# A change to a kernel

A Trainium2 kernel in raw Bass. Each change is traced through the code before it is run; then its result is given, and at the end why.

## The inputs

From the reference program:

~~~python
kernel_name = 'mk_xattn_ffn_d1_seqx_r4_db1f3e'
~~~

The reference program's inputs, by name, type and shape:

~~~text
x: float32 [32, 112, 512]
ctx_2048: float32 [32, 375, 512]
L0_xattn_q_w: float32 [512, 512]
L0_xattn_q_b: float32 [512]
L0_xattn_k_w: float32 [512, 512]
L0_xattn_k_b: float32 [512]
L0_xattn_v_w: float32 [512, 512]
L0_xattn_v_b: float32 [512]
L0_xattn_k_img_w: float32 [512, 512]
L0_xattn_k_img_b: float32 [512]
L0_xattn_v_img_w: float32 [512, 512]
L0_xattn_v_img_b: float32 [512]
L0_xattn_o_w: float32 [512, 512]
L0_xattn_o_b: float32 [512]
L0_xattn_norm_q_w: float32 [512]
L0_xattn_norm_k_w: float32 [512]
L0_xattn_norm_k_img_w: float32 [512]
L0_ffn_w_router: float32 [512]
L0_ffn_wq: float32 [512, 2048]
L0_ffn_bq: float32 [2048]
L0_ffn_wk: float32 [512, 1024]
L0_ffn_bk: float32 [1024]
L0_ffn_wv: float32 [512, 1024]
L0_ffn_bv: float32 [1024]
L0_ffn_wo: float32 [2048, 512]
L0_ffn_w_gate: float32 [512, 2048]
L0_ffn_w_up: float32 [512, 2048]
L0_ffn_w_down: float32 [2048, 512]
L0_ffn_ln1_w: float32 [512]
L0_ffn_ln2_w: float32 [512]
~~~

## The kernel

This version passes the check below. Parts that the changes do not touch are left out, as marked.

~~~python
from contextlib import ExitStack
import concourse.bass as bass
from concourse import mybir
ACT = mybir.ActivationFunctionType
ALU = mybir.AluOpType
AX = mybir.AxisListType
F32 = mybir.dt.float32
F32R = mybir.dt.float32r
BF16 = mybir.dt.bfloat16
B, L, D = 32, 112, 512
IMG, CTX = 257, 375
TXT = CTX - IMG
NH, HD = 16, 32
P = 128
KC = D // P
GH = P // HD
# ... lines 17 to 20 left out
CHUNK_C = TXT + 1
CTXC = TXT + IMG_MAIN
TOK_ROWS = (L, TXT, P, P)
KEY_AT = (None, 0, TAIL + 1, TAIL + 1 + P)
# ... lines 25 to 27 left out
CTX_PARTS = (slice(0, TXT), slice(TXT, CTXC))
CHUNKS = [(0, CHUNK_C), (CHUNK_C, P), (CHUNK_C + P, P)]
TOPK = max(1, int(L * 0.125))
S = B * TOPK
NC = S // L
BPC = B // NC
FH, FKV, FD = 16, 8, 128
FF = 2048
# ... lines 36 to 38 left out
LAG = 3
WARM = 16
MASKED = -1e30
FAR = 1000.0
# ... lines 43 to 48 stand in the diff
VALUE_TILES = [(half, c) for half in range(2) for c in range(EARLY)] + [(half, EARLY) for half in range(2)]
def build(nc, t, out):
    with ExitStack() as ctx:
        def sb(name, shape, dt=F32):
            return ctx.enter_context(nc.sbuf_tensor(name, shape, dt))
        def sem(name):
            return ctx.enter_context(nc.semaphore(name))
        ps = ctx.enter_context(nc.psum_tensor("ps", [P, 8, 512], F32))
        bank0, bank1 = ps[:, 0, :], ps[:, 1, :]
# ... lines 58 to 60 left out
        ident = sb("ident", [P, P])
# ... lines 62 to 67 left out
        later = sb("later", [L, L], BF16)
        slot_far = sb("slot_far", [L, TOPK])
        token_no = sb("token_no", [L, 1])
        token_base = sb("token_base", [L, NC])
        tok = sb("tok", [L, NC], mybir.dt.int32)
# ... lines 73 to 80 left out
        def p1(name, shape, dt=F32):
            return phase1.enter_context(nc.sbuf_tensor(name, shape, dt))
# ... lines 83 to 95 left out
        ctx_raw = p1("ctx_raw", [P, KC, CTXC])
        ctx_hi = p1("ctx_hi", [P, KC, CTXC], F32R)
        ctx_lo = p1("ctx_lo", [P, KC, CTXC], F32R)
# ... lines 99 to 103 left out
        normed_last = under_qT.enter_context(nc.sbuf_tensor("normed_last", [L, D], F32))
# ... lines 105 to 112 left out
        def qp(name, shape, dt=F32):
            return q_phase.enter_context(nc.sbuf_tensor(name, shape, dt))
# ... lines 115 to 125 left out
        v_txt = p1("v_txt", [CHUNK_C, D])
# ... lines 127 to 134 left out
        xh = p1("xh", [L, 2, D])
# ... lines 136 to 142 left out
        v_tail = xh[0:B, 0]
# ... lines 144 to 146 left out
        ones_last = p1("ones_last", [CHUNK_C, HD])
        ones_all = p1("ones_all", [P, HD])
        top = [p1(f"top{e}", [L, P]) for e in range(2)]
        topT = [p1(f"topT{e}", [P, L], F32R) for e in range(2)]
        prob_img = p1("prob_img", [P, 2, GH * L])
        nq_row = prob_img[:].rearrange("p a n -> p (a n)")[:, 0:D]
        prob = p1("prob", [P, 2, 3, GH * L])
        prob_flat = prob[:].rearrange("p a c n -> p (a c n)")
# ... lines 155 to 158 left out
        equal = p1("equal", [L, L])[:]
        chosen = p1("chosen", [L, B], BF16)
# ... lines 161 to 166 stand in the diff
        raw_weights.close()
        over_v_img = ExitStack()
        over_v_img.enter_context(nc.sbuf_tensor("ring_front", [P, 6 * FF], F32))
        x_last = over_v_img.enter_context(nc.sbuf_tensor("x_last", [L, D], F32))
        over_v_img.close()
# ... lines 172 to 193 left out
        hT_lo = over_normed.enter_context(nc.sbuf_tensor("hT_lo", [P, KC, S], F32R))
# ... lines 195 to 215 left out
        mlp.enter_context(nc.sbuf_tensor("mlp_gap", [P, FH * S - 10 * S - 4 * D], F32))
        gate_up_hi = mlp.enter_context(nc.sbuf_tensor("gate_up_hi", [P, 3, 2, KC, P], F32R))
# ... lines 218 to 221 left out
        mid_sq = over_vals.enter_context(nc.sbuf_tensor("mid_sq", [P, KC, S], F32))
        over_vals.close()
# ... lines 224 to 228 left out
        neg_top = sb("neg_top", [L, NC])
        prob_sum = sb("prob_sum", [L, NC])
# ... lines 231 to 236 stand in the diff
        over_cos_k.close()
        cos_k = sb("cos_k", [P, S])
# ... lines 239 to 242 left out
        consts_zeroed, consts_ready = sem("consts_zeroed"), sem("consts_ready")
# ... lines 244 to 247 left out
        pro_full, pro_done, vtail_stored = sem("pro_full"), sem("pro_done"), sem("vtail_stored")
        ctx_loaded, ctx_hi_done, ctx_lo_done = sem("ctx_loaded"), sem("ctx_hi_done"), sem("ctx_lo_done")
# ... lines 250 to 256 left out
        b0_full, b0_done, b1_full, b1_done = sem("b0_full"), sem("b0_done"), sem("b1_full"), sem("b1_done")
# ... lines 258 to 262 left out
        norms_loaded, out_rows_loaded = sem("norms_loaded"), sem("out_rows_loaded")
# ... lines 264 to 266 left out
        top_full, topT_ready, pick_loaded, pick_ready = sem("top_full"), sem("topT_ready"), sem("pick_loaded"), sem("pick_ready")
        st_full, exp_done, img_summed, tail_added = sem("st_full"), sem("exp_done"), sem("img_summed"), sem("tail_added")
        pv_full, norm_step, pv_done = sem("pv_full"), sem("norm_step"), sem("pv_done")
        oT_hi_done, oT_lo_done, xres_loaded, xres_ready = sem("oT_hi_done"), sem("oT_lo_done"), sem("xres_loaded"), sem("xres_ready")
# ... lines 271 to 273 left out
        xh_stored, out_stored, score_turned = sem("xh_stored"), sem("out_stored"), sem("score_turned")
# ... lines 275 to 277 left out
        rank_step, rank_done, chosen_ready, before_full, hot_ready = sem("rank_step"), sem("rank_done"), sem("chosen_ready"), sem("before_full"), sem("hot_ready")
        tok_full, tok_ready, rope_full, rope_ready = sem("tok_full"), sem("tok_ready"), sem("rope_full"), sem("rope_ready")
# ... lines 280 to 297 left out
        down_hi_done, down_lo_done, down_step = sem("down_hi_done"), sem("down_lo_done"), sem("down_step")
        m_hi_done, m_lo_done = sem("m_hi_done"), sem("m_lo_done")
# ... lines 300 to 323 stand in the diff
            return w[:, :, cols], lo[:, :, cols], head_hi[:, t_ % 4]
        def rotated_half(t_):
            return rows4[:, t_ % 4] if t_ < NHEAD - AMONG else rotated[:, t_ % 2]
        @block.sync
        def _(sp):
# ... lines 329 to 346 left out
            def load_tail(n):
                sp.dma_start(v_last[TXT:TXT + 1, :], vtail_dram[bass.ds(n, 1)]).then_inc(vtail_loaded, 16)
            def store(p):
                sp.wait_ge(h_ready, p + 1)
                sp.dma_start(xh_dram.rearrange("(b l) d -> b l d", b=B)[bass.ds(p, 1)].rearrange("o l d -> l (o d)"),
                             xh[:].rearrange("l a d -> l (a d)")).then_inc(xh_stored, 16)
                sp.wait_ge(out_ready, p + 1)
                sp.dma_start(out[bass.ds(p, 1)].rearrange("o l d -> l (o d)"), out_sb[:]).then_inc(out_stored, 16)
            def pre():
# ... lines 356 to 400 left out
                sp.wait_ge(ctx_lo_done, 2)
# ... lines 402 to 404 left out
                sp.wait_ge(pro_done, 2)
                sp.dma_start(vtail_dram, v_tail).then_inc(vtail_stored, 16)
# ... lines 407 to 426 stand in the diff
                sp.dma_start(bv_row[:], t["bv"].partition_broadcast(L)).then_inc(fvec_loaded, 16)
                for c in range(EARLY):
                    sp.wait_ge(gathered[c], 16)
                sp.dma_start(wk, t["wk"].rearrange("(c p) n -> p c n", p=P)).then_inc(ring_loaded[1], 16)
                store(p)
            over_batches(sp, pre, body, last)
            store(B - 1)
            sp.wait_ge(xh_stored, 16 * B)
# ... lines 435 to 446 left out
            for e in range(4):
# ... lines 448 to 450 left out
                else:
                    sp.wait_ge(mid_full, KC)
# ... lines 453 to 462 stand in the diff
                nc.gpsimd.tensor_tensor(tile_var[:, col], tile_mv[:, t_, 1:2], ln_eps[:], ALU.add).then_inc(ln1_fixed, 1)
                pool.wait_ge(ln1_fixed, 2 * t_ + 1)
# ... lines 465 to 468 left out
            def normalise_h(p):
# ... lines 470 to 475 left out
                nc.gpsimd.tensor_scalar(ln2_shift[:], ln2_mv[:, 0:1], ln2_rstd[:], -1.0, ALU.mult, ALU.mult).then_inc(ln2_fixed, 1)
                pool.wait_ge(ln2_fixed, 3 * p + 3)
                pool.sem_inc(passed, 1)
                nc.gpsimd.tensor_scalar(xh[:, 1], xh[:, 0], ln2_rstd[:], ln2_shift[:], ALU.mult, ALU.add).then_inc(h_ready, 1)
            def inverse_rms(n, k):
                pool.wait_ge(sq_done, 3 * n + k)
                nc.gpsimd.tensor_tensor(rstd1[:, k:k + 1], sq_sum[:, k:k + 1], neg_half[:], ALU.pow).then_inc(rms_inv, 1)
            def sum_image(i, g):
# ... lines 484 to 490 stand in the diff
            def residual(i):
                pool.wait_ge(xres_loaded, 16 * i + 16)
                nc.gpsimd.tensor_tensor(xh[:, 0], xh[:, 0], out_bias[:], ALU.add).then_inc(xres_ready, 1)
            def pre():
                nc.gpsimd.memset(ident[:], 0.0)
                nc.gpsimd.memset(later[:], 1.0).then_inc(consts_zeroed, 1)
                pool.wait_ge(consts_zeroed, 1)
                nc.gpsimd.affine_select(out=ident[:], in_=ident[:], compare_op=ALU.not_equal, fill=1.0, base=0,
# ... lines 499 to 539 left out
                nc.gpsimd.tensor_tensor(rstd1[0:B, 4:5], sq_sum[0:B, 4:5], rms_eps[0:B], ALU.add).then_inc(tail_step, 1)
# ... lines 541 to 544 left out
                pool.wait_ge(qp_full, NT)
                nc.gpsimd.memset(k_hi[:, :, NKEY - 1:NKEY].bitcast(F32), 0.0)
# ... lines 547 to 569 stand in the diff
            def token_roots(cols, turn):
                pool.wait_ge(sums_ready, cols.stop)
                nc.gpsimd.tensor_scalar(sums[:, cols], sums[:, cols], 1.0 / D, RMS_EPS, ALU.mult, ALU.add).then_inc(root_ready, 1)
                pool.wait_ge(root_ready, turn)
                nc.gpsimd.tensor_tensor(rstd[:, cols], sums[:, cols], neg_half[0:L].to_broadcast([L, cols.stop - cols.start]), ALU.pow).then_inc(rstd_ready, 1)
            def value_weights_lo(half, part):
# ... lines 576 to 591 stand in the diff
                pool.wait_ge(xres_loaded, 16 * i + 16)
                nc.gpsimd.tensor_tensor(x_last[:], x_last[:], out_bias[:], ALU.add).then_inc(xres_ready, 1)
# ... lines 594 to 596 left out
            over_batches(pool, pre, body, last)
# ... lines 598 to 655 left out
        def _(act):
            def split_ctx(n, part):
                cols = CTX_PARTS[part]
                if part == 0:
                    act.wait_ge(ctx_loaded, 16 * n + 16)
                nc.scalar.activation(ctx_hi[:, :, cols], ctx_raw[:, :, cols], ACT.Copy).then_inc(ctx_hi_done, 1)
# ... lines 662 to 679 left out
            def squares(n, k):
                rows = TOK_ROWS[k]
                _, done, _, slot = key_slot(n, k)
# ... lines 683 to 689 left out
            def split_kq(n):
                act.wait_ge(q_loaded, 16 * n + 16)
                nc.scalar.activation(q_hi[:], q_all[:], ACT.Copy)
                for k in range(1, 4):
                    rows = TOK_ROWS[k]
                    cols = slice(KEY_AT[k], KEY_AT[k] + rows)
                    k_turned = ps[:, 2 + k, 0:KC * rows].rearrange("p (c l) -> p c l", c=KC)
                    act.wait_ge(turned, 3 * n + k)
                    nc.scalar.activation(k_hi[:, :, cols], k_turned, ACT.Copy)
                    last = nc.scalar.activation(k_all[:, :, cols], k_turned, ACT.Copy)
# ... lines 700 to 713 stand in the diff
                dst = (v_a, v_b)[k]
                act.wait_ge(full, slot + 1)
                if not isinstance(n, int) or n:
# ... lines 717 to 724 stand in the diff
            def pre():
                def query_piece(c):
                    act.wait_ge(centred, c + 1)
                    nc.scalar.activation(w_hi["q"][:, c, :], stage[:, c // 2, D * (c % 2):D * (c % 2) + D], ACT.Copy).then_inc(piece_hi, 1)
# ... lines 729 to 737 left out
                for k in range(NT + 1):
# ... lines 739 to 757 left out
                    if k in (22, 24):
                        split_ctx(0, k // 2 - 11)
# ... lines 760 to 763 left out
                act.wait_ge(pro_done, 1)
                act.wait_ge(sq_done, 3)
# ... lines 766 to 792 stand in the diff
            def value_weights_hi(half):
                act.wait_ge(ring_loaded[0], 16)
                cols = slice(512 * half, 512 * half + 512)
                nc.scalar.activation(wv_hi[:, :, cols], wv[:, :, cols], ACT.Copy).then_inc(w_hi_done, 1)
            def token_squares(c):
                act.wait_ge(gathered[c], 16)
                if c:
                    act.wait_ge(sums_ready, c)
                nc.scalar.activation(tok_junk[:], xh_sel[:, c, 1], ACT.Square, accum_out=sums[:, c:c + 1]).then_inc(sums_ready, 1)
            def token_normed(c):
                nc.scalar.activation(normed[:, c], xh_sel[:, c, 1], ACT.Copy, scale=rstd[:, c:c + 1]).then_inc(normed_ready, 1)
            def hT_early(kc):
# ... lines 805 to 821 stand in the diff
                o_hi_part(i, 0)
                act.wait_ge(rstd_ready, 1)
                token_normed(0)
                exps(i, 3)
# ... lines 826 to 835 left out
            def weights_hi(t_):
# ... lines 837 to 841 left out
                w, _, hi = head_weights(t_)
# ... lines 843 to 940 left out
        def _(dve):
# ... lines 942 to 957 left out
            def add_bias(n, k):
                rows, bias = TOK_ROWS[k], (None, k_bias, ki_bias, ki_bias)[k]
                full, done, bank, slot = key_slot(n, k)
                dve.wait_ge(full, slot + 1)
                nc.vector.tensor_tensor(proj[0:rows, k - 1, 0:D], bank[0:rows], bias[0:rows], ALU.add).then_inc(done, 1)
            def scale_k(n, k):
                rows = TOK_ROWS[k]
                dve.wait_ge(rms_inv, 3 * n + k)
                nc.vector.scalar_tensor_tensor(proj[0:rows, k - 1, 0:D], proj[0:rows, k - 1, 0:D], rstd1[0:rows, k:k + 1],
                                               (w_txt if k == 1 else w_img)[0:rows], ALU.mult, ALU.mult).then_inc(scaled, 1)
            def tail_keys(n):
                dve.wait_ge(turned, 3 * n + 1)
                nc.vector.tensor_copy(k_hi[:, :, TAIL:TAIL + 1], k_tail[:, :, bass.ds(n, 1)])
                nc.vector.tensor_copy(k_all[:, :, TAIL:TAIL + 1], k_tail[:, :, bass.ds(n, 1)]).then_inc(k_tail_done, 1)
            def group_max(i, g):
                dve.wait_ge(s_full, 4 * i + g + 1)
                if g % 2 == 0:
                    dve.wait_ge(top_full, 2 * i - 1 + g // 2 if not isinstance(i, int) or i else 0)
                rows = top[g // 2][:].rearrange("l (j r) -> l j r", j=GH)
                nc.vector.tensor_reduce(rows[:, :, 2 * g], ps[0:L, 2:6, 0:TXT], AX.X, ALU.max)
                nc.vector.tensor_reduce(rows[:, :, 2 * g + 1], ps[0:L, 2:6, TAIL:CTX], AX.X, ALU.max).then_inc(s_done, 1)
# ... lines 979 to 985 stand in the diff
                bank = ps[:, 6 + g % 2, 0:4 * L].rearrange("p (k q) -> p k q", k=4)
                nc.vector.reciprocal(rec[:], bank[:, 2:4]).then_inc(norm_step, 1)
                dve.wait_ge(norm_step, 8 * i + 2 * g + 1)
                nc.vector.tensor_tensor(o_two[:], bank[:, 0:2], rec[:], ALU.mult).then_inc(norm_step, 1)
                dve.wait_ge(norm_step, 8 * i + 2 * g + 2)
                if g == 0 and (not isinstance(i, int) or i):
                    dve.wait_ge(oT_lo_done, i)
                nc.vector.scalar_tensor_tensor(oT[:, g], o_two[:, 0], v_bias[:, g:g + 1], o_two[:, 1], ALU.add, ALU.add).then_inc(pv_done, 1)
# ... lines 994 to 996 left out
            def add_residual(p):
                dve.wait_ge(b1_full, o_slot(p) + 1)
                dve.wait_ge(xres_ready, p + 1)
                nc.vector.tensor_tensor(xh[:, 0], bank1[0:L], xh[:, 0], ALU.add).then_inc(b1_done, 1)
            def ln2(p):
                dve.wait_ge(b1_done, o_slot(p) + 1)
                nc.vector.bn_stats(ln2_stats[:], xh[:, 0]).then_inc(ln2_step, 1)
                dve.wait_ge(ln2_step, 2 * p + 1)
                dve.sem_inc(passed, 1)
                nc.vector.bn_aggr(ln2_mv[:], ln2_stats[:]).then_inc(ln2_step, 1)
            def ranks(q):
                dve.wait_ge(score_turned, q + 1)
                score_row = ps[0:L, 7, 2 * L:3 * L]
                nc.vector.scalar_tensor_tensor(equal, score_row, score_now[:], later[:], ALU.is_equal, ALU.mult).then_inc(rank_step, 1)
                dve.wait_ge(rank_step, q + 1)
                nc.vector.scalar_tensor_tensor(equal, score_row, score_now[:], equal, ALU.is_ge, ALU.subtract,
                                               accum_out=rank[:, bass.ds(q, 1)]).then_inc(rank_done, 1)
            def score(p):
                dve.wait_ge(h_ready, p + 1)
                dve.wait_ge(out_stored, 16 * p + 16)
                nc.vector.scalar_tensor_tensor(score_junk[:], xh[:, 1], 1.0, wr[:], ALU.mult, ALU.mult,
                                               accum_out=score_now[:]).then_inc(score_ready, 1)
            def pre():
# ... lines 1020 to 1040 left out
                for k in range(1, NT):
# ... lines 1042 to 1055 left out
                    if k in (24, 26):
                        part, cols = k // 2 - 12, CTX_PARTS[k // 2 - 12]
                        dve.wait_ge(ctx_hi_done, part + 1)
                        nc.vector.tensor_tensor(ctx_lo[:, :, cols], ctx_raw[:, :, cols], ctx_hi[:, :, cols].bitcast(F32), ALU.subtract).then_inc(ctx_lo_done, 1)
                    if k == 22:
                        dve.wait_ge(vecs_loaded, 16)
                        nc.vector.tensor_tensor(v_bias[:], vecs[:, 0, :], vecs[:, 1, :], ALU.add).then_inc(vecs_ready, 1)
# ... lines 1063 to 1073 stand in the diff
                dve.wait_ge(tail_step, 3)
                nc.vector.scalar_tensor_tensor(tail_proj, tail_proj, sq_sum[0:B, 4:5], w_img[0:B], ALU.mult, ALU.mult).then_inc(tail_scaled, 1)
                dve.wait_ge(out_rows_loaded, 16 * 2)
# ... lines 1077 to 1080 left out
                dve.wait_ge(consts_ready, 3)
                tail_keys(0)
            def choose(rows, turn):
                dve.wait_ge(rank_done, rows.stop)
                nc.vector.tensor_scalar(chosen[:, rows], rank[:, rows], TOPK + 0.5, None, ALU.is_lt).then_inc(chosen_ready, 1)
# ... lines 1086 to 1139 stand in the diff
            def hT_rest(kc):
                at = FH + FKV + kc
# ... lines 1142 to 1157 stand in the diff
                normalise(i, 2)
                normalise(i, 3)
                o_rest_part(i, 2)
                o_rest_part(i, 3)
                dve.wait_ge(fvec_loaded, 16)
                dve.wait_ge(hT_full, KC)
                hT_rest(0)
                hT_rest(1)
# ... lines 1166 to 1321 left out
        def _(pe):
# ... lines 1323 to 1362 left out
            def keys(n, k):
                cols, w, rows = ((slice(0, TXT), "k", TXT), (slice(TXT, TXT + P), "k_img", P), (slice(TXT + P, CTXC), "k_img", P))[k]
                if k < 2:
                    pe.wait_ge(ctx_lo_done, 2 * n + k + 1)
                full, done, bank, slot = key_slot(n, k + 1)
                if not isinstance(n, int) or n or k == 2:
                    pe.wait_ge(done, slot)
                project(bank[0:rows], ctx_hi, ctx_lo, cols, w).then_inc(full, 1)
# ... lines 1371 to 1376 left out
            def values(n, k, chunks=range(KC)):
                cols, w, rows = ((slice(TXT, TXT + P), "v_img", P), (slice(TXT + P, CTXC), "v_img", P), (slice(0, TXT), "v", TXT))[k]
                full, done, bank, slot = value_slot(n, k)
                if 0 in chunks:
                    pe.wait_ge(done, slot)
                last = project(bank[0:rows], ctx_hi, ctx_lo, cols, w, chunks)
                if KC - 1 in chunks:
                    last.then_inc(full, 1)
            def output(i, chunks=range(KC)):
                if 0 in chunks:
                    pe.wait_ge(b1_done, o_slot(i))
                    pe.wait_ge(oT_lo_done, i + 1)
                made = project(bank1[0:L], oT_hi, oT_lo, slice(0, L), "o", chunks)
                if KC - 1 in chunks:
                    made.then_inc(b1_full, 1)
            def scores(i, g):
# ... lines 1393 to 1397 left out
                for j in range(GH):
                    head = slice(HD * j, HD * (j + 1))
                    last = nc.tensor.matmul(ps[0:L, 2 + j, 0:NKEY], q_hi[head, g, :], k_hi[head, g, :], start=True, stop=True)
                last.then_inc(s_full, 1)
            def turn_top(i, e):
# ... lines 1403 to 1409 stand in the diff
            def scores_T(i, g):
                if g == 0:
                    pe.wait_ge(s_done, 4 * i + 4)
                else:
                    pe.wait_ge(exp_done, 8 * i + 2 * g)
                if g % 2 == 0:
                    pe.wait_ge(topT_ready, 2 * i + 1 + g // 2)
                def products(c, stop):
                    at, rows = CHUNKS[c]
                    for j in range(GH):
                        head = slice(HD * j, HD * (j + 1))
                        made = nc.tensor.matmul(ps[0:rows, 2 + j, c * L:(c + 1) * L], k_all[head, g, at:at + rows], q_all[head, g, :],
# ... lines 1422 to 1427 left out
                for j in range(GH):
                    head = slice(HD * j, HD * (j + 1))
                    nc.tensor.matmul(ps[:, 2 + j, L:3 * L].rearrange("p (c q) -> p c q", c=2), pick_img[head, g, :],
                                     topT[g // 2][head, :].unsqueeze(1).to_broadcast([HD, 2, L]), start=True, stop=False)
                products(1, False)
                products(2, True).then_inc(st_full, 1)
            def weighted_values(i, g, n):
# ... lines 1435 to 1446 stand in the diff
                for slot, terms in sources:
                    for e, (left, right, rows) in enumerate(terms):
                        if slot == 2 and n is not None:
                            pe.wait_ge(tail_added, 4 * i + g + 1)
                        for j in range(GH):
                            h = GH * g + j
                            cols = slice(HD * h, HD * (h + 1)) if slot < 2 else slice(0, HD)
# ... lines 1454 to 1456 left out
            def pre():
                pe.wait_ge(consts_ready, 1)
                for _ in range(WARM):
                    nc.tensor.transpose(ps[:, 5, 0:P], ident[:], ident[:])
                weight_means()
                first_queries()
                for k in range(1, NT):
                    queries(k, 0)
                    if k >= 2:
                        turn_q(k - 2)
# ... lines 1467 to 1541 stand in the diff
                pe.wait_ge(oT_lo_done, i + g + 1)
                made = project(bank1[0:L], oT_hi, oT_lo, slice(0, L), "o", range(g, g + 1))
                if g == KC - 1:
                    made.then_inc(b1_full, 1)
# ... lines 1546 to 1569 stand in the diff
                weighted_values(i, 3, None)
                output_part(i, 0)
                output_part(i, 1)
                pe.wait_ge(normed_ready, EARLY)
                for kc in range(KC):
                    for c in range(EARLY):
                        made = nc.tensor.transpose(ps[:, 2 + kc, c * L:(c + 1) * L], normed[:, c, kc * P:(kc + 1) * P], ident[0:L, 0:L])
# ... lines 1577 to 1582 left out
            def value_tile(m, chunks=range(KC)):
# ... lines 1584 to 1588 left out
                cols, w_cols = slice(c * L, (c + 1) * L), slice(512 * half, 512 * half + 512)
# ... lines 1590 to 1799 left out
~~~

## The check

Each version is built for the chip and then run in the instruction-level simulator with its race detector on. The run must end, and the outputs must be finite and agree with the reference within bounds. A version can fail by a data race, a semaphore race, a deadlock, NaN or inf, wrong values, a read of memory that it has not written, or a refusal by the build. The simulator fills memory that was never written with NaN and refuses most reads of bytes that still belong to an earlier tile.

## Change 1, to the kernel above

~~~diff
--- before.py
+++ after.py
@@ -43,6 +43,7 @@
 EARLY = NC - 1
 EARLY_B = EARLY * BPC
 RANK_BANK = (None, 6, 0)
+RANK_COL = (None, 2 * L, 0)
 HEADS = [*range(FH, FH + FKV), *range(FH)]
 NHEAD = FH + FKV
 AMONG = LAG + 1
@@ -161,6 +162,8 @@
         before = p1("before", [L, B])
         slot_hot = p1("slot_hot", [L, B, TOPK])
         tok_junk = p1("tok_junk", [L, D], BF16)
+        third_img = p1("third_img", [P, 2, GH * L])
+        prob_img_keys = (prob[:, 0, 1:3, :], prob[:, 1, 1:3, :], third_img[:])
         phase1.close()
         raw_weights = ExitStack()
         ring = [raw_weights.enter_context(nc.sbuf_tensor(f"ring{j}", [P, 4 * FF], F32)) for j in range(3)]
@@ -231,6 +234,9 @@
         ones_col = sb("ones_col", [P, 1])
         table_warm = sb("table_warm", [L, 1])
         over_cos_k = ExitStack()
+        third_txt = over_cos_k.enter_context(nc.sbuf_tensor("third_txt", [P, GH * L], F32))
+        prob_txt_keys = (prob[:, 0, 0, :], prob[:, 1, 0, :], third_txt[:])
+        over_cos_k.close()
         attn_lo = over_cos_k.enter_context(nc.sbuf_tensor("attn_lo", [P, 2, S], F32R))
         over_cos_k.close()
         rotated = over_cos_k.enter_context(nc.sbuf_tensor("rotated", [P, 2, S], F32))
@@ -300,24 +306,31 @@
         block = ctx.enter_context(nc.Block())
         def key_slot(n, k):
             if k == 2:
-                return b1_full, b1_done, bank1, 3 * n - 1 if not isinstance(n, int) or n else 0
-            return b0_full, b0_done, bank0, 4 * n + k // 2
+                return b0_full, b0_done, bank0, 3 * n
+            after_text = k // 3
+            early = isinstance(n, int) and n < 2
+            return b1_full, b1_done, bank1, 3 * n + after_text if early else 4 * n - 2 + after_text
         def value_slot(n, k):
-            if k == 1:
-                return b1_full, b1_done, bank1, 3 * n if not isinstance(n, int) or n else 1
-            return b0_full, b0_done, bank0, 4 * n + 2 + k // 2
+            if k == 2:
+                return b1_full, b1_done, bank1, 4 * n + 1 if not isinstance(n, int) or n else 2
+            return b0_full, b0_done, bank0, 3 * n + 1 + k
         def o_slot(i):
-            return 3 * i + 4 if not isinstance(i, int) or i < B - 1 else 3 * B - 1
+            return 4 * i + 8 if not isinstance(i, int) or i < B - 2 else 3 * B + 30 + i - (B - 2)
         def over_batches(eng, pre, body, last):
             pre()
-            body(0, 1, 2, None)
-            body(1, 2, 3, 0)
+            body(0, 1, 2, None, None)
+            body(1, 2, 3, 0, None)
             with eng.Fori(2, B - 2) as i:
-                body(i, i + 1, i + 2, i - 1)
-            body(B - 2, B - 1, None, B - 3)
-            last(B - 1, B - 2)
+                body(i, i + 1, i + 2, i - 1, i - 2)
+            body(B - 2, B - 1, None, B - 3, B - 4)
+            last(B - 1, B - 2, B - 3)
+        def prob_of(g):
+            return prob_txt_keys[g % 3], prob_img_keys[g % 3]
         PIECES = 2 * len(W)
         PIECE_AT = {5 * j // 2: j + 2 for j in range(PIECES - 2)}
+        def rank_cols(turn, cols):
+            at = RANK_COL[turn]
+            return ps[0:L, RANK_BANK[turn], at + cols.start:at + cols.stop]
         def head_weights(t_):
             h = HEADS[t_]
             w, lo, cols = (wq, wq_lo, slice(h * FD, (h + 1) * FD)) if h < FH else (wk, wk_lo, slice((h - FH) * FD, (h - FH + 1) * FD))
@@ -407,20 +420,29 @@
                 sp.wait_ge(vtail_stored, 16)
                 sp.wait_ge(consts_ready, 3)
                 load_tail(0)
-            def body(i, n, m, p):
+            def load_xres(p):
+                sp.dma_start(xh[:, 0], t["x"][bass.ds(p, 1)].rearrange("o t d -> t (o d)")).then_inc(xres_loaded, 16)
+            def body(i, n, m, p, q):
+                if p is not None:
+                    sp.wait_ge(pv_full, 4 * i)
+                    load_tail(i)
+                if q is not None:
+                    store(q)
+                    sp.wait_ge(xh_stored, 16 * q + 16)
+                if p is not None:
+                    load_xres(p)
                 if m is not None:
                     sp.wait_ge(ctx_lo_done, 2 * m)
                     load_ctx(m)
-                if p is not None:
-                    store(p)
-                    sp.wait_ge(xh_stored, 16 * i)
-                sp.dma_start(xh[:, 0], t["x"][bass.ds(i, 1)].rearrange("o t d -> t (o d)")).then_inc(xres_loaded, 16)
                 sp.wait_ge(st_full, 4 * i + 4)
                 load_q(n)
-                sp.wait_ge(pv_full, 4 * n)
-                load_tail(n)
-            def last(i, p):
-                sp.wait_ge(b1_full, value_slot(i, 1)[3] + 1)
+            def last(i, p, q):
+                sp.wait_ge(pv_full, 4 * i)
+                load_tail(i)
+                store(q)
+                sp.wait_ge(xh_stored, 16 * q + 16)
+                load_xres(p)
+                sp.wait_ge(b0_full, value_slot(i, 1)[3] + 1)
                 sp.wait_ge(xres_ready, i)
                 sp.dma_start(x_last[:], t["x"][bass.ds(i, 1)].rearrange("o t d -> t (o d)")).then_inc(xres_loaded, 16)
                 sp.wait_ge(scaled, 3 * i + 3)
@@ -453,10 +475,10 @@
                 sp.dma_start(w_down[:, 4 * e:4 * e + 4], t["w_down"].rearrange("(c p) n -> p c n", p=P)[:, 4 * e:4 * e + 4]).then_inc(ring_loaded[2], 16)
         @block.gpsimd
         def _(pool):
-            def split_ctx(n):
-                for part, cols in enumerate(CTX_PARTS):
-                    pool.wait_ge(ctx_hi_done, 2 * n + part + 1)
-                    nc.gpsimd.tensor_tensor(ctx_lo[:, :, cols], ctx_raw[:, :, cols], ctx_hi[:, :, cols].bitcast(F32), ALU.subtract).then_inc(ctx_lo_done, 1)
+            def split_ctx(n, part):
+                cols = CTX_PARTS[part]
+                pool.wait_ge(ctx_hi_done, 2 * n + part + 1)
+                nc.gpsimd.tensor_tensor(ctx_lo[:, :, cols], ctx_raw[:, :, cols], ctx_hi[:, :, cols].bitcast(F32), ALU.subtract).then_inc(ctx_lo_done, 1)
             def invert_spread(t_):
                 col = slice(t_, t_ + 1)
                 pool.wait_ge(ln1_step, 2 * t_ + 2)
@@ -484,7 +506,8 @@
                 pool.wait_ge(exp_done, 8 * i + 2 * g + 2)
                 if not isinstance(i, int) or i or g >= 2:
                     pool.wait_ge(pv_full, 4 * i + g - 1)
-                nc.gpsimd.tensor_tensor(prob_img[:, g % 2], prob[:, g % 2, 1, :], prob[:, g % 2, 2, :], ALU.add).then_inc(img_summed, 1)
+                image = prob_of(g)[1]
+                nc.gpsimd.tensor_tensor(prob_img[:, g % 2], image[:, 0, :], image[:, 1, :], ALU.add).then_inc(img_summed, 1)
             def output(p):
                 pool.wait_ge(score_ready, p + 1)
                 nc.gpsimd.tensor_tensor(out_sb[:], xh[:, 0], xh[:, 1], ALU.add).then_inc(out_ready, 1)
@@ -547,23 +570,24 @@
                 nc.gpsimd.memset(k_all[:, :, NKEY - 1:NKEY], 0.0)
                 nc.gpsimd.memset(v_txt[:], 0.0)
                 nc.gpsimd.memset(v_last[:], 0.0).then_inc(consts_ready, 1)
-            def body(i, n, m, p):
-                split_ctx(n)
-                if p is not None:
-                    normalise_h(p)
+            def body(i, n, m, p, q):
+                split_ctx(n, 0)
+                if q is not None:
+                    output(q)
+                split_ctx(n, 1)
+                sum_image(i, 0)
                 inverse_rms(n, 1)
-                if p is not None:
-                    output(p)
-                sum_image(i, 0)
+                if p is None:
+                    pool.wait_ge(out_rows_loaded, 16 * 2)
+                else:
+                    residual(p)
+                sum_image(i, 1)
                 inverse_rms(n, 2)
-                sum_image(i, 1)
                 inverse_rms(n, 3)
                 sum_image(i, 2)
                 sum_image(i, 3)
-                if p is None:
-                    pool.wait_ge(out_rows_loaded, 16 * 2)
-                pool.wait_ge(tail_added, 4 * i + 4)
-                residual(i)
+                if p is not None:
+                    normalise_h(p)
             def gather(c):
                 nc.gpsimd.indirect_dma_start(xh_sel[:, c].rearrange("l a d -> l (a d)"), None, xh_dram[0:EARLY_B * L] if c < EARLY else xh_dram,
                                              bass.IndirectOffsetOnAxis(ap=tok[:, c:c + 1], axis=0)).then_inc(gathered[c], 16)
@@ -576,16 +600,18 @@
                 pool.wait_ge(w_hi_done, half + 1)
                 at = (slice(None), slice(2 * part, 2 * part + 2), slice(512 * half, 512 * half + 512))
                 return nc.gpsimd.tensor_tensor(wv_lo[at], wv[at], wv_hi[at].bitcast(F32), ALU.subtract)
-            def last(i, p):
+            def last(i, p, q):
                 pool.wait_ge(tok_ready, 1)
                 pool.wait_ge(xh_stored, 16 * EARLY_B)
                 pool.wait_ge(scaled, 3 * i + 3)
                 pool.wait_ge(k_tail_done, i + 1)
                 for c in range(EARLY):
                     gather(c)
+                output(q)
                 pool.wait_ge(oT_lo_done, i)
                 value_weights_lo(0, 0)
                 value_weights_lo(0, 1).then_inc(w_lo_done, 1)
+                residual(p)
                 normalise_h(p)
                 token_roots(slice(0, EARLY), 1)
                 output(p)
@@ -700,14 +726,17 @@
                 last.then_inc(kq_done, 1)
             def turn_top(i, e):
                 act.wait_ge(top_full, 2 * i + e + 1)
-                nc.scalar.activation(topT[e][:], ps[:, 7, e * L:(e + 1) * L], ACT.Copy).then_inc(topT_ready, 1)
+                nc.scalar.activation(topT[e][:], ps[:, 6, e * L:(e + 1) * L], ACT.Copy).then_inc(topT_ready, 1)
             def exps(i, g):
+                text, image = prob_of(g)
                 act.wait_ge(st_full, 4 * i + g + 1)
-                if g >= 2:
-                    act.wait_ge(pv_full, 4 * i + g - 1)
-                nc.scalar.activation(prob[0:CHUNK_C, g % 2, 0, :].rearrange("p (j q) -> p j q", j=GH),
+                if g == 3:
+                    act.wait_ge(pv_full, 4 * i + 1)
+                elif not isinstance(i, int) or i:
+                    act.wait_ge(pv_full, 4 * i)
+                nc.scalar.activation(text[0:CHUNK_C].rearrange("p (j q) -> p j q", j=GH),
                                      ps[0:CHUNK_C, 2:6, 0:L], ACT.Exp).then_inc(exp_done, 1)
-                nc.scalar.activation(prob[:, g % 2, 1:3, :].rearrange("p c (j q) -> p j c q", j=GH),
+                nc.scalar.activation(image.rearrange("p c (j q) -> p j c q", j=GH),
                                      ps[:, 2:6, L:3 * L].rearrange("p j (c q) -> p j c q", c=2), ACT.Exp).then_inc(exp_done, 1)
             def value_image(n, k):
                 full, done, bank, slot = value_slot(n, k)
@@ -717,8 +746,9 @@
                     act.wait_ge(pv_full, 4 * n)
                 nc.scalar.activation(dst[:], bank, ACT.Copy).then_inc(done, 1)
             def value_text(i):
-                act.wait_ge(b0_full, 4 * i + 4)
-                nc.scalar.activation(v_txt[0:TXT], bank0[0:TXT], ACT.Copy).then_inc(b0_done, 1)
+                full, done, bank, slot = value_slot(i, 2)
+                act.wait_ge(full, slot + 1)
+                nc.scalar.activation(v_txt[0:TXT], bank[0:TXT], ACT.Copy).then_inc(done, 1)
             def o_hi(i):
                 act.wait_ge(pv_done, 4 * i + 4)
                 nc.scalar.activation(oT_hi[:], oT, ACT.Copy).then_inc(oT_hi_done, 1)
@@ -766,27 +796,25 @@
                 nc.scalar.activation(sq_junk[0:B, 0:D], tail_proj, ACT.Square, scale=D ** -0.5, accum_out=sq_sum[0:B, 4:5]).then_inc(tail_step, 1)
                 act.wait_ge(consts_ready, 3)
                 split_kq(0)
-                value_image(0, 0)
-            def body(i, n, m, p):
+            def body(i, n, m, p, q):
+                value_image(i, 0)
+                value_text(i)
+                split_ctx(n, 0)
+                act.wait_ge(b0_full, value_slot(i, 1)[3] + 1)
+                split_ctx(n, 1)
                 value_image(i, 1)
+                turn_top(i, 0)
+                turn_top(i, 1)
+                exps(i, 0)
                 if p is not None:
                     o_hi(p)
-                else:
-                    act.wait_ge(consts_ready, 3)
-                value_text(i)
-                split_ctx(n, 0)
-                split_ctx(n, 1)
-                turn_top(i, 0)
                 squares(n, 1)
-                turn_top(i, 1)
-                exps(i, 0)
+                exps(i, 1)
                 squares(n, 2)
-                exps(i, 1)
                 squares(n, 3)
                 exps(i, 2)
                 exps(i, 3)
                 split_kq(n)
-                value_image(n, 0)
             def o_hi_part(i, g):
                 act.wait_ge(pv_done, 4 * i + g + 1)
                 nc.scalar.activation(oT_hi[:, g], oT[:, g], ACT.Copy).then_inc(oT_hi_done, 1)
@@ -805,17 +833,18 @@
                 act.wait_ge(hT_full, kc + 1)
                 at = FH + FKV + kc
                 nc.scalar.activation(hT_hi[:, kc, 0:EARLY * L], ps[:, 2 + kc, 0:EARLY * L], ACT.Copy, scale=fvec[:, at:at + 1]).then_inc(hT_hi_done, 1)
-            def last(i, p):
-                value_image(i, 1)
+            def last(i, p, q):
+                value_image(i, 0)
                 o_hi(p)
                 value_weights_hi(0)
+                value_text(i)
                 value_weights_hi(1)
+                turn_top(i, 0)
                 token_squares(0)
-                turn_top(i, 0)
+                value_image(i, 1)
+                token_squares(1)
                 turn_top(i, 1)
-                token_squares(1)
                 exps(i, 0)
-                value_text(i)
                 token_squares(2)
                 exps(i, 1)
                 exps(i, 2)
@@ -979,7 +1008,7 @@
             def add_tail(i, g):
                 dve.wait_ge(img_summed, 4 * i + g + 1)
                 last_rows = slice(P - HD, CHUNK_C)
-                nc.vector.scalar_tensor_tensor(prob_img[last_rows, g % 2], prob[last_rows, g % 2, 0, :], ones_last[last_rows, 0:1],
+                nc.vector.scalar_tensor_tensor(prob_img[last_rows, g % 2], prob_of(g)[0][last_rows], ones_last[last_rows, 0:1],
                                                prob_img[last_rows, g % 2], ALU.mult, ALU.add).then_inc(tail_added, 1)
             def normalise(i, g):
                 dve.wait_ge(pv_full, 4 * i + g + 1)
@@ -1063,11 +1092,11 @@
                     add_q_bias(k)
                 dve.wait_ge(rows_loaded, 16 * 2)
                 dve.wait_ge(rows_ready, 1)
+                add_bias(0, 2)
                 add_bias(0, 1)
-                add_bias(0, 2)
                 scale_k(0, 1)
+                scale_k(0, 2)
                 add_bias(0, 3)
-                scale_k(0, 2)
                 scale_k(0, 3)
                 dve.wait_ge(pro_full, 1)
                 nc.vector.tensor_tensor(tail_proj, ps[0:B, 7, :], ki_bias[0:B], ALU.add).then_inc(pro_done, 1)
@@ -1086,54 +1115,58 @@
             def place(rows, turn):
                 dve.wait_ge(before_full, turn)
                 dve.wait_ge(chosen_ready, turn)
-                nc.vector.scalar_tensor_tensor(before[:, rows], chosen[:, rows], -FAR, ps[0:L, RANK_BANK[turn], rows], ALU.mult, ALU.add).then_inc(hot_ready, 1)
+                nc.vector.scalar_tensor_tensor(before[:, rows], chosen[:, rows], -FAR, rank_cols(turn, rows), ALU.mult, ALU.add).then_inc(hot_ready, 1)
                 dve.wait_ge(hot_ready, 2 * turn - 1)
                 many = [L, rows.stop - rows.start, TOPK]
                 nc.vector.tensor_tensor(slot_hot[:, rows], before[:, rows].unsqueeze(2).to_broadcast(many),
                                         slot_far[:].unsqueeze(1).to_broadcast(many), ALU.is_equal).then_inc(hot_ready, 1)
             def tokens(chunks, turn):
                 dve.wait_ge(tok_full, turn)
-                nc.vector.tensor_tensor(tok[:, chunks], ps[0:L, RANK_BANK[turn], B + chunks.start:B + chunks.stop], token_base[:, chunks], ALU.add).then_inc(tok_ready, 1)
-            def body(i, n, m, p):
+                nc.vector.tensor_tensor(tok[:, chunks], rank_cols(turn, slice(B + chunks.start, B + chunks.stop)), token_base[:, chunks], ALU.add).then_inc(tok_ready, 1)
+            def body(i, n, m, p, q):
                 group_max(i, 0)
                 if m is None:
                     dve.wait_ge(topk_loaded, 16 * 3)
                     choose(slice(0, EARLY_B), 1)
+                group_max(i, 1)
+                if p is not None:
+                    normalise(p, 2)
+                else:
+                    dve.wait_ge(pro_full, 2)
+                    nc.vector.tensor_copy(v_tail, ps[0:B, 6, :]).then_inc(pro_done, 1)
+                group_max(i, 2)
+                if q is not None:
+                    score(q)
+                group_max(i, 3)
+                if p is not None:
+                    normalise(p, 3)
+                add_bias(n, 1)
                 if p is not None:
                     o_rest(p)
-                group_max(i, 1)
-                if p is not None:
-                    add_residual(p)
-                group_max(i, 2)
-                if p is None:
-                    dve.wait_ge(pro_full, 2)
-                    nc.vector.tensor_copy(v_tail, ps[0:B, 6, :]).then_inc(pro_done, 1)
-                if p is not None:
-                    ln2(p)
+                add_tail(i, 0)
+                if q is not None:
+                    ranks(q)
+                scale_k(n, 1)
+                add_bias(n, 2)
                 if m is None:
                     place(slice(0, EARLY_B), 1)
-                group_max(i, 3)
-                add_bias(n, 1)
-                if p is not None:
-                    score(p)
-                add_bias(n, 2)
+                scale_k(n, 2)
+                add_tail(i, 1)
+                add_bias(n, 3)
                 if m is None:
                     tokens(slice(0, EARLY), 1)
-                scale_k(n, 1)
-                add_tail(i, 0)
-                add_bias(n, 3)
-                scale_k(n, 2)
-                if p is not None:
-                    ranks(p)
                 normalise(i, 0)
-                add_tail(i, 1)
                 scale_k(n, 3)
                 normalise(i, 1)
                 add_tail(i, 2)
+                tail_keys(n)
+                if p is not None:
+                    add_residual(p)
+                    ln2(p)
                 add_tail(i, 3)
-                normalise(i, 2)
-                tail_keys(n)
-                normalise(i, 3)
+                if m is None:
+                    normalise(i, 2)
+                    normalise(i, 3)
             def o_rest_part(i, g):
                 dve.wait_ge(oT_hi_done, i + g + 1)
                 nc.vector.tensor_tensor(oT_lo[:, g], oT[:, g], oT_hi[:, g].bitcast(F32), ALU.subtract).then_inc(oT_lo_done, 1)
@@ -1142,16 +1175,18 @@
                 dve.wait_ge(hT_hi_done, kc + 1)
                 nc.vector.scalar_tensor_tensor(hT_lo[:, kc, 0:EARLY * L], ps[:, 2 + kc, 0:EARLY * L], fvec[:, at:at + 1],
                                                hT_hi[:, kc, 0:EARLY * L].bitcast(F32), ALU.mult, ALU.subtract).then_inc(hT_ready, 1)
-            def last(i, p):
+            def last(i, p, q):
                 group_max(i, 0)
                 o_rest(p)
                 group_max(i, 1)
+                score(q)
                 group_max(i, 2)
+                group_max(i, 3)
                 add_residual(p)
-                group_max(i, 3)
                 ln2(p)
+                ranks(q)
+                normalise(i, 0)
                 score(p)
-                normalise(i, 0)
                 normalise(i, 1)
                 o_rest_part(i, 0)
                 o_rest_part(i, 1)
@@ -1403,7 +1438,11 @@
                 pe.wait_ge(s_done, 4 * i + 2 * e + 2)
                 if e:
                     pe.wait_ge(topT_ready, 2 * i + 1)
-                nc.tensor.transpose(ps[:, 7, e * L:(e + 1) * L], top[e][:], ident[0:L, 0:L]).then_inc(top_full, 1)
+                if not isinstance(i, int) or i:
+                    pe.wait_ge(pv_done, 4 * i - 1)
+                else:
+                    pe.wait_ge(pro_done, 2)
+                nc.tensor.transpose(ps[:, 6, e * L:(e + 1) * L], top[e][:], ident[0:L, 0:L]).then_inc(top_full, 1)
             def turn_score(p):
                 pe.wait_ge(score_ready, p + 1)
                 nc.tensor.transpose(ps[0:L, 7, 2 * L:3 * L], score_now[:].to_broadcast([L, L]), ident[0:L, 0:L]).then_inc(score_turned, 1)
@@ -1435,12 +1474,14 @@
                 pe.wait_ge(exp_done, 8 * i + 2 * g + 2)
                 if g == 0:
                     pe.wait_ge(vtail_loaded, 16 * i + 16)
-                    pe.wait_ge(b0_done, 4 * i + 4)
-                    pe.wait_ge(b1_done, value_slot(i, 1)[3] + 1)
-                if g >= 2:
+                    for k in (1, 2):
+                        _, done, _, slot = value_slot(i, k)
+                        pe.wait_ge(done, slot + 1)
+                if g >= 2 or not isinstance(i, int) or i:
                     pe.wait_ge(pv_done, 4 * i + g - 1)
                 bank = 6 + g % 2
-                p_c, p_a, p_b = (prob[:, g % 2, c, :] for c in range(3))
+                p_c, image = prob_of(g)
+                p_a, p_b = image[:, 0, :], image[:, 1, :]
                 image_sum = ((ones_all, prob_img[:, g % 2], P),) if n is not None else ((ones_last, p_c, CHUNK_C), (ones_all, p_a, P), (ones_all, p_b, P))
                 sources = ((0, ((v_last, p_c, CHUNK_C), (v_a, p_a, P), (v_b, p_b, P))), (1, ((v_txt, p_c, CHUNK_C),)),
                            (3, ((ones_txt, p_c, CHUNK_C),)), (2, image_sum))
@@ -1467,75 +1508,77 @@
                     queries(k, 1)
                 pe.wait_ge(piece_lo, PIECES)
                 pe.wait_ge(qp_done, NT - 1)
-                keys(0, 0)
+                keys(0, 1)
                 turn_q(NT - 2)
                 pe.wait_ge(qp_done, NT)
-                keys(0, 1)
+                keys(0, 0)
                 turn_q(NT - 1)
+                values(0, 0)
                 keys(0, 2)
                 pe.wait_ge(tail_split, 2)
                 project(ps[0:B, 7, :], k_tail_hi, k_tail_lo, slice(0, B), "k_img").then_inc(pro_full, 1)
                 pe.wait_ge(q_copied, NT)
                 for k in range(1, 4):
                     turn(0, k)
-                values(0, 0)
                 pe.wait_ge(tail_scaled, 1)
                 for c in range(KC):
                     last = nc.tensor.transpose(ps[:, 7, c * B:(c + 1) * B], tail_proj[:, c * P:(c + 1) * P], ident[0:B, 0:B])
                 last.then_inc(tail_turned, 1)
-                values(0, 1)
                 pe.wait_ge(tail_ready, 1)
                 pe.wait_ge(pick_ready, 1)
             hot = slot_hot[:].rearrange("l b k -> l (b k)")
             def count_before(rows, turn):
                 pe.wait_ge(chosen_ready, turn)
-                nc.tensor.matmul(ps[0:L, RANK_BANK[turn], rows], later[:], chosen[:, rows], start=True, stop=True).then_inc(before_full, 1)
+                nc.tensor.matmul(rank_cols(turn, rows), later[:], chosen[:, rows], start=True, stop=True).then_inc(before_full, 1)
             def find_tokens(chunks, turn):
                 pe.wait_ge(hot_ready, 2 * turn)
                 for c in chunks:
-                    made = nc.tensor.matmul(ps[0:L, RANK_BANK[turn], B + c:B + c + 1], hot[:, c * L:(c + 1) * L], token_no[:], start=True, stop=True)
+                    made = nc.tensor.matmul(rank_cols(turn, slice(B + c, B + c + 1)), hot[:, c * L:(c + 1) * L], token_no[:], start=True, stop=True)
                 made.then_inc(tok_full, 1)
-            def body(i, n, m, p):
+            def body(i, n, m, p, q):
                 scores(i, 0)
-                values(i, 2)
-                scores(i, 1)
                 if p is not None:
-                    output(p)
+                    weighted_values(p, 2, n)
+                    weighted_values(p, 3, n)
                 else:
                     project(ps[0:B, 6, :], k_tail_hi, k_tail_lo, slice(0, B), "v_img").then_inc(pro_full, 1)
+                scores(i, 1)
+                values(i, 2)
                 scores(i, 2)
-                if p is not None:
+                values(i, 1)
+                turn_top(i, 0)
+                scores(i, 3)
+                keys(n, 0)
+                turn_top(i, 1)
+                scores_T(i, 0)
+                keys(n, 1)
+                if q is not None:
                     pe.wait_ge(pv_done, 4 * i)
+                    turn_score(q)
                 if m is None:
+                    pe.wait_ge(topT_ready, 2 * i + 2)
                     count_before(slice(0, EARLY_B), 1)
-                turn_top(i, 0)
-                keys(n, 0)
-                scores(i, 3)
-                keys(n, 1)
+                scores_T(i, 1)
+                keys(n, 2)
                 if m is None:
                     find_tokens(range(EARLY), 1)
-                turn_top(i, 1)
-                scores_T(i, 0)
-                keys(n, 2)
-                if p is not None:
-                    pe.wait_ge(topT_ready, 2 * i + 2)
-                    turn_score(p)
-                scores_T(i, 1)
+                scores_T(i, 2)
                 if m is None:
                     pe.wait_ge(tok_ready, 1)
                 weighted_values(i, 0, n)
-                values(n, 0, range(0, 2))
-                scores_T(i, 2)
-                if p is not None:
-                    pe.wait_ge(rank_done, i)
+                if q is not None:
+                    pe.wait_ge(rank_done, q + 1)
                 weighted_values(i, 1, n)
                 scores_T(i, 3)
-                values(n, 0, range(2, 4))
-                weighted_values(i, 2, n)
-                weighted_values(i, 3, n)
+                if p is not None:
+                    output(p)
+                if m is None:
+                    weighted_values(i, 2, n)
+                    weighted_values(i, 3, n)
+                pe.wait_ge(exp_done, 8 * i + 8)
                 for k in range(1, 4):
                     turn(n, k)
-                values(n, 1)
+                values(n, 0)
             def output_part(i, g):
                 if g == 0:
                     pe.wait_ge(b1_done, o_slot(i))
@@ -1546,24 +1589,29 @@
             def fill(bank, turns):
                 for _ in range(turns):
                     nc.tensor.transpose(ps[:, bank, 0:P], ident[:], ident[:])
-            def last(i, p):
+            def last(i, p, q):
                 scores(i, 0)
-                values(i, 2, range(0, 2))
+                values(i, 2, range(0, 3))
                 scores(i, 1)
+                values(i, 2, range(3, 4))
+                values(i, 1, range(0, 2))
+                scores(i, 2)
+                turn_top(i, 0)
+                values(i, 1, range(2, 3))
                 output(p, range(0, 2))
-                scores(i, 2)
-                pe.wait_ge(pv_done, 4 * i)
-                turn_top(i, 0)
+                scores(i, 3)
+                values(i, 1, range(3, 4))
                 output(p, range(2, 4))
-                scores(i, 3)
-                values(i, 2, range(2, 4))
                 turn_top(i, 1)
                 scores_T(i, 0)
-                pe.wait_ge(b1_done, o_slot(p) + 1)
-                fill(1, 10)
+                pe.wait_ge(pv_done, 4 * i)
+                turn_score(q)
+                pe.wait_ge(b0_done, value_slot(i, 1)[3] + 1)
+                fill(0, 10)
                 scores_T(i, 1)
                 weighted_values(i, 0, None)
                 scores_T(i, 2)
+                pe.wait_ge(rank_done, q + 1)
                 weighted_values(i, 1, None)
                 scores_T(i, 3)
                 weighted_values(i, 2, None)
~~~

### Trace

1. Hunks in order.
- `RANK_COL`: the turn-1 ranks move to column 224.
- `third_img`, `third_txt`: a third set of exponential buffers; `third_txt` lies in the bytes of `cos_k`.
- `key_slot`, `value_slot`, `o_slot`: banks 0 and 1 and their semaphores are renumbered.
- `over_batches`: a fifth argument `q`, two batches back. Also new: `prob_of`, `rank_cols`.
- SP: `load_tail(i)` moves to the next body, `store(q)`, `load_xres(p)`.
- Pool: split context in two parts, `output(q)`, `residual(p)`, `normalise_h(p)` last.
- ACT: `turn_top` reads bank 6; `exps` has new waits; value copies move.
- DVE: the body is reordered, `normalise(p, 2)` and `normalise(p, 3)` are deferred, and `tail_keys(n)` precedes `add_tail(i, 3)`.
- PE: `turn_top` writes bank 6; `weighted_values(p, 2..3)` are deferred except in the body with `m is None`; `last` is reordered.

2. Bank 1 slots. The prologue takes keys 0 and 1. Body 0 takes text values 2, then keys 3 and 4 of batch 1. Body 1 takes 5, 6, 7, then `o_slot(0)` = 8. Body 2 takes 9, 10, 11, 12. Body 30 takes text values 121, keys 122 and 123, and `o_slot(29)` = 124. `last` takes 125, 126, 127, where `3 * B + 30 + i - (B - 2)` gives 126 and 127. The order of issue matches.

3. Bank 0 slots: `keys(n, 1)` takes 3n, `values(n, 0)` 3n+1, `values(n, 1)` 3n+2. The prologue issues 0 and 1, body 0 issues 2, 3, 4, and `last` issues 95. The SP wait in `last` is 96. This closes.

4. Is a prob buffer overwritten while read? Group 3 reuses set 0 and waits for `pv_full` 4i+1, which is `weighted_values(i, 0)`. Groups 0 to 2 wait for 4i, which covers groups 2 and 3 of the previous batch. Both pool sums and tail adds precede those products through `tail_added`. The visible uses close. Later users of the bytes below `third_img` and `cos_k` are partly in left-out lines, and the space total cannot be formed.

5. Bank 6: `turn_top(i, 0)` waits for `pv_done` 4i-1, so `normalise(p, 2)` has read it. In batch 0 it waits for `pro_done` 2. `weighted_values(i, 0, n)` follows `scores_T(i, 2)`, which waits for `topT_ready` 2i+2. In `last` it follows only `scores_T(i, 1)`, but `exp_done` comes from `exps(i, 0)`, issued on ACT after `turn_top(i, 1)`; the Trainium skill's PSUM page calls the ScalarE queue strict FIFO. Ranks at columns 224 to 247 and tokens at 256 to 258 fit the bank, and `pe.wait_ge(tok_ready, 1)` stands before the next full use.

6. Bank 7: `turn_score(q)` waits for `pv_done` 4i, and `weighted_values(i, 1, n)` comes after `rank_done` q+1. This closes.

7. `xh`: `load_xres(p)` follows `out_ready` q+1 and `xh_stored` 16q+16. `residual(p)` waits for 16p+16, and `normalise_h(p)` comes after it on Pool. `score(q)` waits for `out_stored` 16q+16, one store more than the stores before it; the same constant in the passing code means a left-out line supplies the first 16. The shift by one body keeps the relation.

8. A middle trip, i = 5, n = 6. DVE issues `add_tail(5, 2)`, then `tail_keys(6)`, which waits for `turned` 19, then `add_tail(5, 3)`. PE issues `scores_T(5, 3)`, `output(4)`, waits for `exp_done` 48, then `turn(6, 1)`. `weighted_values(5, 3, ...)` comes only in body 6. So `turn(6, 1)` does not need `add_tail(5, 3)`, and `turned` reaches 19. `scaled` comes from `scale_k(6, 1..3)`, all before `tail_keys(6)`. No cycle.

9. Body 0 is like it, with `p is None`: the bank-6 projection precedes `scores(0, 1)`, and DVE copies it after `group_max(0, 1)`. No cycle. Body 1 first meets `output(0)`: it needs `b1_done` 8, given by `add_bias(2, 3)`, and `oT_lo_done` 1, given by `o_rest(0)`. Both stand earlier on DVE.

10. Body 30: `body(B - 2, B - 1, None, B - 3, B - 4)`, so i = 30, n = 31, m is None. Does the extra branch keep step 8's order? PE now runs, after `output(p)`:
`if m is None: weighted_values(i, 2, n); weighted_values(i, 3, n)`, then `pe.wait_ge(exp_done, 8 * i + 8)` and `turn(n, k)`.
In `weighted_values`, slot 2 has `if slot == 2 and n is not None: pe.wait_ge(tail_added, 4 * i + g + 1)`. With n = 31 and g = 3 the wait is for `tail_added` 124. For g = 2 it is 123, which `add_tail(30, 2)` supplies, since it stands before `tail_keys`.

11. Who supplies 124? Each `add_tail` adds one, four per body, so the 124th is `add_tail(30, 3)`. On DVE the order is `add_tail(i, 2)`, `tail_keys(n)`, `add_residual(p)`, `ln2(p)`, `add_tail(i, 3)`. `tail_keys(31)` opens with `dve.wait_ge(turned, 3 * n + 1)`, that is 94.

12. Who supplies `turned` 94? `split_kq(n)` waits for `3 * n + k` for k = 1 to 3, so each `turn(n, k)` counts one. Batches 0 to 30 give 93, and the 94th is `turn(31, 1)`. On PE that is behind `weighted_values(30, 3, 31)`. PE waits for `tail_added` 124, DVE waits for `turned` 94, and neither queue passes its wait. Could another engine raise either? The printed `tail_added` increment is only in `add_tail`, and `turned` counts PE's transposes. The old body had `add_tail(i, 3)` before `tail_keys(n)`, and so had no cycle. This one is closed on every schedule.

13. Remaining: `last`. `weighted_values(31, g, None)` skips the `tail_added` wait. The SP wait on `xres_ready` 31 needs `residual(30)`, behind `value_weights_lo(0, 0)`, which needs `ring_loaded[0]`. That load is not in the printed SP body or `last`; its place is left out. `fill(0, 10)` waits for `b0_done` 96, given by `value_image(31, 1)`. Nothing here comes before body 30.

14. Weighing: the slots, the three prob sets, bank 6, bank 7 and `xh` close in the loop. The byte layout stays unseen, so an overlap there is only possible. The cycle between PE and DVE in body 30 is certain: `tail_keys(31)` needs `turn(31, 1)`, which needs `weighted_values(30, 3)`, which needs `add_tail(30, 3)`, which stands behind `tail_keys(31)`. The forecast is a run that stops in the second-to-last batch.

Verdict before the run: it deadlocks (chance of passing: 3 in 100).

### Result

The version deadlocked.

~~~text
DeadlockException: Deadlock detected!
simulate(): machine quiescent with 31 timeline(s) still parked — deadlock:
  core 0 I-1762: parked on SemWait { wait: SyncWait { sync_type: semaphore, id: 144, ant_name: Some("turned"), wait_mode: sem_ge_imm, wait_value: Some(94), wait_reg: None }, receive_overhead_ns: 8 }
  core 0 I-3212: parked on SemWait { wait: SyncWait { sync_type: semaphore, id: 144, ant_name: Some("turned"), wait_mode: sem_ge_imm, wait_value: Some(94), wait_reg: None }, receive_overhead_ns: 7 }
  core 0 I-360: parked on SemWait { wait: SyncWait { sync_type: semaphore, id: 165, ant_name: Some("pv_full"), wait_mode: sem_ge_imm, wait_value: Some(124), wait_reg: None }, receive_overhead_ns: 0 }
[cut]
~~~

## Trying a fix

Steps 10 to 12 found it: the printed waits on `turned` 94 fit DVE's `tail_keys(31)` and ACT's `split_kq(31)`, and that on `pv_full` 124 fits SP's `load_tail(31)`; the list is cut. A repair has to issue `add_tail(30, 3)` before `tail_keys(31)`.

~~~diff
--- before.py
+++ after.py
@@ -1160,9 +1160,9 @@
                 normalise(i, 1)
                 add_tail(i, 2)
+                add_tail(i, 3)
                 tail_keys(n)
                 if p is not None:
                     add_residual(p)
                     ln2(p)
-                add_tail(i, 3)
                 if m is None:
                     normalise(i, 2)
~~~

`add_tail(i, 3)` needs `img_summed` 4i+4, which rests on the exponentials and `weighted_values(i, 1, n)`, never on `turned`. So `tail_added` 124 arrives, PE reaches `turn(31, 1)`, and `tail_keys(31)` follows. No count or byte changes. The printed waits of `last` close when followed. The risk is what the stop hid: left-out lines after the batches may still hold old slot numbers of banks 0 and 1, or overwrite `third_txt` or `third_img` too early. Chance of passing: 73 in 100.

The patched version passed the check.

The run confirms that issuing `add_tail(i, 3)` first ends the deadlock, and that the deadlock hid no second fault that the check sees; the patched version was not run on a chip. This is a cure. It gives up `tail_keys(n)`, `add_residual(p)` and `ln2(p)` ahead of `add_tail(i, 3)` in every body, though only body 30 needed a new order; an order chosen by `m is None` would do (not run). "A repair has to issue `add_tail(30, 3)` before `tail_keys(31)`" is too strict: on PE, issuing `turn(31, 1)` before `weighted_values(30, 3, 31)` would also break this cycle. "never on `turned`" is too wide: the products need earlier turns, only not those of batch n.

## Why change 1 failed

The rule: two in-order queues deadlock when each stands at a wait that only an increment issued later by the other can meet. The code decides this. Bodies 0 to 29 of the failing version defer the products of groups 2 and 3 to the next body; body 30 runs them in place. The passing kernel also ran them before the turns, but `add_tail(i, 3)` stood before `tail_keys(n)`. A chip would hang too, since the waits are unsatisfiable on any schedule; the Trainium skill's page on debugging hangs names such waits as a cause (not run).

The trace in hindsight. Steps 10 to 12 decided it and hold. Step 8 is right that a middle trip is free of the cycle, and step 10 asked whether the branch kept that order.

Step 7 leaned on a left-out line for the first 16 of `out_stored`, step 4 left the byte layout open, and step 13 left the load behind `ring_loaded[0]` open. The patched version, which differs from the failing one only in the place of `add_tail(i, 3)`, settles these doubts as far as the simulator's check goes.

To carry over. When a software pipeline defers work by one body but a drain branch such as `m is None` does it in place, trace that body separately, and compare the order of waits and increments on each pair of engines there, not only in a middle trip.
